# A change to a kernel

A Trainium2 kernel in raw Bass for eight cores. Each change is traced through the code before it is run; then its result is given, and at the end why.

## The inputs

From the reference program:

~~~python
kernel_name = 'mk_prb_d1_jaxref_1024_4d715f'
def setup_inputs(seed: int = 0):
    np.random.seed(seed)
    _w = jnp.asarray
    def _L0_attn_setup():
        import jax, jax.numpy as jnp
        import numpy as np
        NUM_HEADS = 16
        EPS = 1e-05
        key = jax.random.key(seed)
        ks = jax.random.split(key, 9)
        B, S, D = (2, 2048, 1024)
        s = 1.0 / np.sqrt(D)
        return {'x': jax.random.normal(ks[0], (B, S, D), dtype=jnp.float32), 'Wq': jax.random.uniform(ks[1], (D, D), jnp.float32, -s, s), 'bq': jax.random.uniform(ks[2], (D,), jnp.float32, -s, s), 'Wk': jax.random.uniform(ks[3], (D, D), jnp.float32, -s, s), 'bk': jax.random.uniform(ks[4], (D,), jnp.float32, -s, s), 'Wv': jax.random.uniform(ks[5], (D, D), jnp.float32, -s, s), 'bv': jax.random.uniform(ks[6], (D,), jnp.float32, -s, s), 'Wo': jax.random.uniform(ks[7], (D, D), jnp.float32, -s, s), 'bo': jax.random.uniform(ks[8], (D,), jnp.float32, -s, s)}
    _L0_attn_in = _L0_attn_setup()
    def _L0_ffn_setup():
        import jax, jax.numpy as jnp
        import numpy as np
        LN_EPS = 1e-12
        key = jax.random.key(seed)
        ks = jax.random.split(key, 8)
        B, S, H, I, E = (4, 2048, 1024, 4096, 8)
        sH = 1.0 / np.sqrt(H)
        sI = 1.0 / np.sqrt(I)
        return {'hidden_states': jax.random.normal(ks[0], (B, S, H), dtype=jnp.float32), 'Wr': jax.random.uniform(ks[1], (E, H), jnp.float32, -sH, sH), 'W1': jax.random.uniform(ks[2], (E, H, I), jnp.float32, -sH, sH), 'b1': jax.random.uniform(ks[3], (E, I), jnp.float32, -sH, sH), 'Wo': jax.random.uniform(ks[4], (I, H), jnp.float32, -sI, sI), 'bo': jax.random.uniform(ks[5], (H,), jnp.float32, -sI, sI), 'gamma': jnp.ones((H,), jnp.float32), 'beta': jnp.zeros((H,), jnp.float32)}
    _L0_ffn_in = _L0_ffn_setup()
    _d = {
        "L0_attn_x": _L0_attn_in["x"],
        "L0_attn_Wq": _L0_attn_in["Wq"],
        "L0_attn_bq": _L0_attn_in["bq"],
        "L0_attn_Wk": _L0_attn_in["Wk"],
        "L0_attn_bk": _L0_attn_in["bk"],
        "L0_attn_Wv": _L0_attn_in["Wv"],
        "L0_attn_bv": _L0_attn_in["bv"],
        "L0_attn_Wo": _L0_attn_in["Wo"],
        "L0_attn_bo": _L0_attn_in["bo"],
        "L0_ffn_Wr": _L0_ffn_in["Wr"],
        "L0_ffn_W1": _L0_ffn_in["W1"],
        "L0_ffn_b1": _L0_ffn_in["b1"],
        "L0_ffn_Wo": _L0_ffn_in["Wo"],
        "L0_ffn_bo": _L0_ffn_in["bo"],
        "L0_ffn_gamma": _L0_ffn_in["gamma"],
        "L0_ffn_beta": _L0_ffn_in["beta"],
    }
    _x0 = _d["L0_attn_x"]
    _d["L0_attn_x"] = jax.random.normal(jax.random.fold_in(jax.random.key(seed), 1), (4, 4096, 1024), dtype=_x0.dtype)
    del _x0
    return _d
~~~

## The kernel

This version passes the check below. Parts that the changes do not touch are left out, as marked.

~~~python
import numpy as np
import ml_dtypes
from contextlib import ExitStack
import concourse.bass as bass
import concourse.mybir as mybir
from concourse.bass_utils import run_bass_kernel_spmd
F32 = mybir.dt.float32
BF16 = mybir.dt.bfloat16
I32 = mybir.dt.int32
AF = mybir.ActivationFunctionType
ALU = mybir.AluOpType
AX = mybir.AxisListType.X
BF = ml_dtypes.bfloat16
D = 1024
S = 4096
T = 2048
NE = 8
NP = 8
CAP = 288
NSLOT = NE * CAP
NBLK = NSLOT // 128
NPASS = 8
XR = 864
HR = 768
EPS1 = 1e-5
EPS3 = 1e-12
def groups_first():
    out = []
    for k in range(4):
        out.append([("Q", k), ("K", k), ("K", 4 + k), ("V", k), ("NQ", k), ("NK", k),
                    ("V", 4 + k), ("NK", 4 + k)])
# ... lines 32 to 40 stand in the diff
def n_units(kind):
    return 8 if kind in ("Q", "K", "V") else 1
def base_of(g):
    return 32 * g + (1 if g >= 2 else 0)
# ... lines 45 to 62 stand in the diff
    x_h = nc.dram_tensor("xseq", [S, D], F32, kind="ExternalInput").ap()
    wq_h = nc.dram_tensor("wq_c", [NP, 128, 1024], F32, kind="ExternalInput").ap()
    wk_h = nc.dram_tensor("wk_c", [NP, 128, 1024], F32, kind="ExternalInput").ap()
    wv_h = nc.dram_tensor("wv_c", [NP, 128, 1024], F32, kind="ExternalInput").ap()
# ... lines 67 to 70 left out
    bo_h = nc.dram_tensor("bo_b", [128, D], F32, kind="ExternalInput").ap()
    bo2_h = nc.dram_tensor("bo2_b", [128, D], F32, kind="ExternalInput").ap()
    ga_h = nc.dram_tensor("ga_b", [128, D], F32, kind="ExternalInput").ap()
    be_h = nc.dram_tensor("be_b", [128, D], F32, kind="ExternalInput").ap()
    y_h = nc.dram_tensor("y", [T, D], F32, kind="ExternalOutput").ap()
    xn_scr = nc.dram_tensor("xn_scr", [T, D], BF16, kind="Internal").ap()
    xb_scr = nc.dram_tensor("xb_scr", [T, D], F32, kind="Internal").ap()
    res_scr = nc.dram_tensor("res_scr", [T, D], F32, kind="Internal").ap()
# ... lines 79 to 91 left out
    cb[:, 256:384] = np.triu(np.ones((128, 128)))
# ... lines 93 to 95 left out
    ctx = ExitStack()
    with ctx:
        E = ctx.enter_context
        def sb(stack, name, cols, dt):
            return stack.enter_context(nc.sbuf_tensor(name, [128, cols], dt))
        constf = sb(ctx, "constf", 144, F32)
        constb = sb(ctx, "constb", 384, BF16)
        small = sb(ctx, "small", 344, F32)
        idf, w8, ecol = constf[:, 0:128], constf[:, 128:136], constf[:, 136:144]
        idb, bones, up = constb[:, 0:128], constb[:, 128:256], constb[:, 256:384]
        wrt, b1s = small[:, 0:64], small[:, 64:320]
        bqs, bks, bvs = small[:, 320:328], small[:, 328:336], small[:, 336:344]
        epsA = sb(ctx, "epsA", 1, F32)
        epsC = sb(ctx, "epsC", 1, F32)
        bn = [sb(ctx, f"bn{j}", 12, F32) for j in range(2)]
        mv = [sb(ctx, f"mv{j}", 2, F32) for j in range(2)]
        sd = [sb(ctx, f"sd{j}", 1, F32) for j in range(2)]
        rs = [sb(ctx, f"rs{j}", 1, F32) for j in range(2)]
        nmr = [sb(ctx, f"nmr{j}", 1, F32) for j in range(2)]
        nta = sb(ctx, "nta", 1, F32)
        ntb = sb(ctx, "ntb", 1, F32)
        mx = sb(ctx, "mx", 12, F32)
        mq = sb(ctx, "mq", 1, F32)
        mk = sb(ctx, "mk", 1, F32)
        msw = sb(ctx, "msw", 1, F32)
        msi = sb(ctx, "msi", 1, I32)
        negm = [sb(ctx, f"negm{j}", 1, F32) for j in range(2)]
        desti = sb(ctx, "desti", 16, I32)
        tokid = sb(ctx, "tokid", 16, I32)
# ... lines 125 to 131 stand in the diff
        wo2 = sb(ctx, "wo2", 32 * 1024, BF16)
        st_a = ExitStack()
        O_u = sb(st_a, "O_u", 16 * 1024, BF16)
        wo = sb(st_a, "wo", 8 * 1024, BF16)
        st_a.close()
        st_a = ExitStack()
        xtf = [sb(st_a, f"xtf{j}", D, F32) for j in range(2)]
# ... lines 139 to 141 left out
        xe = [sb(st_a, f"xe{j}", D, BF16) for j in range(4)]
        xb = [sb(st_a, f"xb{j}", D, F32) for j in range(2)]
        rb = [sb(st_a, f"rb{j}", D, F32) for j in range(2)]
        gas = sb(st_a, "gas", D, F32)
        bes = sb(st_a, "bes", D, F32)
# ... lines 147 to 151 left out
        sums = sb(st_w, "sums", 512, F32)
        rec = sb(st_w, "rec", 512, F32)
        ones = sb(st_w, "ones", 128, BF16)
# ... lines 155 to 158 left out
        oh = sb(st_w, "oh", 128, BF16)
# ... lines 160 to 169 left out
        w1r = [sb(ctx, f"w1r{j}", 2048, BF16) for j in range(4)]
        st_b = ExitStack()
        KT = [None, None]
        QT = [None, None]
        V = [None, None]
        KT[0] = sb(st_b, "KT0", S, BF16)
        QT[0] = sb(st_b, "QT0", T, BF16)
        V[0] = sb(st_b, "V0", 32 * 192, BF16)
        wqkv = [sb(st_b, f"wqkv{j}", 3072, BF16) for j in range(2)]
        sqq = sb(st_b, "sqq", 2048, BF16)
        st_c = ExitStack()
# ... lines 181 to 187 stand in the diff
        xnb = [sb(st_c, f"xnb{j}", D, BF16) for j in range(2)]
        xt = [sb(st_c, f"xt{j}", D, F32) for j in range(4)]
# ... lines 190 to 199 stand in the diff
        def ps(stack, name, cols, dt):
            return stack.enter_context(nc.psum_tensor(name, [128, cols], dt))
        pa = ExitStack()
        sc = [ps(pa, f"sc{j}", 1024, F32) for j in range(2)]
        acc = [ps(pa, f"acc{j}", 512, F32) for j in range(2)]
        fb = [ps(pa, f"fb{j}", 512, F32) for j in range(2)]
# ... lines 206 to 216 left out
        def sem(name):
            return E(nc.semaphore(name))
        s_cst = sem("s_cst")
        s_bos = sem("s_bos")
# ... lines 221 to 234 left out
        s_F = sem("s_F")
        s_E = sem("s_E")
        s_E0 = sem("s_E0")
        s_sqr = sem("s_sqr")
# ... lines 239 to 245 stand in the diff
        s_d = sem("s_d")
        s_lg = sem("s_lg")
        s_oh = sem("s_oh")
        s_dst = sem("s_dst")
# ... lines 250 to 256 left out
        s_ob = sem("s_ob")
# ... lines 258 to 262 left out
        s_rs = [sem(f"s_rs{j}") for j in range(2)]
        s_gb = sem("s_gb")
# ... lines 265 to 288 left out
        idx = [index_of(g) for g in range(NP)]
        plans = [fill_plan(g) for g in range(NP - 1)]
        n_groups = base_of(NP)
        pos_last = {g: max(idx[g].values()) for g in range(NP)}
        out_ve, out_se, n_ve, n_se = {}, {}, 0, 0
        for g in range(NP):
            for key, f in sorted(idx[g].items(), key=lambda kv: kv[1]):
                if g == 0 and key[0] in ("Q", "K"):
                    n_se += 1
                    out_se[f] = n_se
                else:
                    n_ve += 1
                    out_ve[f] = n_ve
        done_at = []
# ... lines 303 to 311 stand in the diff
            if g == 0:
                return 3 * (i % 4) + (1 if kind == "NQ" else 2 if i < 4 else 3)
            return 12 + 3 * (g - 1) + (1 if kind == "NQ" else 2 if i < 4 else 3)
        def square_slot(g, key):
            kind, i = key
            if g == 0:
                return 0 if kind == "NQ" else 1 if i < 4 else 2
            return i % 4
        def blocks_of_step(e):
            lo = (CAP * (e - 1)) // 128 if e >= 1 else 0
            return list(range(lo, CAP * e // 128)) if e >= 1 else []
        def loads_of_step(e):
            if e + 1 >= NE:
                return []
            lo = -(-CAP * (e + 1) // 128)
            return list(range(lo, -(-CAP * (e + 2) // 128)))
        in_order = [("T", b) for b in range(3)]
        for e in range(NE + 1):
            outs = [(b, oc) for b in blocks_of_step(e) for oc in range(32)]
            for ic in range(32):
                if ic % 8 == 4 and ic // 8 >= 1 and ic // 8 - 1 < len(loads_of_step(e)):
                    in_order.append(("T", loads_of_step(e)[ic // 8 - 1]))
# ... lines 334 to 336 left out
        def sp_ffn_lists(sy, p):
            lo = p * NSLOT
            with nc.allow_non_contiguous_dma(reason="slot lists"):
                sy.dma_start(out=idxg[:, :], in_=perm_g[bass.ds(lo, NSLOT), :].rearrange(
                    "(b p) o -> p (b o)", p=128)).then_inc(f_ix, 16)
                sy.dma_start(out=idxs[:, :], in_=perm_s[bass.ds(lo, NSLOT), :].rearrange(
                    "(b p) o -> p (b o)", p=128)).then_inc(f_ix, 16)
        def sp_ffn_weights(sy):
            for k in range(NE * 16):
                if k >= 4:
                    sy.wait_ge(f_Z, 2 * (k - 4) + 2)
                sy.dma_start(out=w1r[k % 4][:, :], in_=w1bf[k]).then_inc(f_w[k % 4], 16)
# ... lines 349 to 353 left out
        def _(sy):
            for i in range(32):
                row = (i // 2) * 128 + (T if i % 2 else 0)
                if i >= 4:
                    sy.wait_ge(s_nm, i - 3)
                sy.dma_start(out=xt[i % 4][:, :], in_=x_h[row:row + 128, :]).then_inc(s_xl[i % 4], 16)
            sy.wait_ge(s_dst, 1)
            n = sy.value_load(npi[0:1, 0:1])
# ... lines 362 to 367 stand in the diff
            sy.wait_ge(s_O, 32)
            for j in range(4):
                sy.wait_ge(s_w1c[j], 16 * 32)
            for k in range(4):
# ... lines 372 to 383 stand in the diff
            with sy.If(n > 1):
                with sy.Fori(1, n) as p:
                    meet(sy)
                    sp_ffn_lists(sy, p)
                    sp_ffn_weights(sy)
# ... lines 389 to 394 left out
        def gp_gather_rows(ge, b):
            if b >= 2:
                ge.wait_ge(f_sc[b % 2], 16 * (b // 2))
            ge.indirect_dma_start(
                out=xb[b % 2][:, :], out_offset=None, in_=xb_scr[:, :],
                in_offset=bass.IndirectOffsetOnAxis(idxg[:, b:b + 1], 0)).then_inc(f_xb[b % 2], 16)
            ge.indirect_dma_start(
                out=rb[b % 2][:, :], out_offset=None, in_=res_scr[:, :],
                in_offset=bass.IndirectOffsetOnAxis(idxg[:, b:b + 1], 0)).then_inc(f_rb[b % 2], 16)
            ge.indirect_dma_start(
                out=xg[b % 2][:, :], out_offset=None, in_=x_h[0:T, :],
# ... lines 406 to 412 stand in the diff
            ge.tensor_tensor(out=rb[b % 2][:, :], in0=rb[b % 2][:, :], in1=xg[b % 2][:, :],
                             op=ALU.add).then_inc(f_xa, 1)
            ge.wait_ge(f_xa, b + 1)
            ge.tensor_tensor(out=rb[b % 2][:, :], in0=rb[b % 2][:, :], in1=bes[:, :],
                             op=ALU.add).then_inc(f_be, 1)
        def gp_scatter(ge, b):
            ge.wait_ge(f_o, b + 1)
            ge.indirect_dma_start(
                out=y_h[:, :], out_offset=bass.IndirectOffsetOnAxis(idxs[:, b:b + 1], 0),
                in_=xb[b % 2][:, :], in_offset=None,
                bounds_check=T - 1, oob_is_err=False).then_inc(f_sc[b % 2], 16)
        def gp_ffn(ge, first):
            nxt = 4
            for b in range(NBLK):
                while nxt < NBLK and in_order.index(("T", nxt - 4)) < in_order.index(("Y", b)):
                    gp_gather_xe(ge, nxt)
                    nxt += 1
                    if nxt == 6:
# ... lines 431 to 438 stand in the diff
                    for j in range(2):
                        gp_beta(ge, j)
                    while nxt < NBLK and in_order.index(("T", nxt - 4)) < in_order.index(("Y", b)):
# ... lines 442 to 448 left out
        def _(ge):
            def load_w(g):
                ge.dma_start(out=wqkv[g % 2][:, 0:1024], in_=wq_h[g]).then_inc(s_w[g % 2], 16)
                ge.dma_start(out=wqkv[g % 2][:, 1024:2048], in_=wk_h[g]).then_inc(s_w[g % 2], 16)
                ge.dma_start(out=wqkv[g % 2][:, 2048:3072], in_=wv_h[g]).then_inc(s_w[g % 2], 16)
            load_w(0)
            ge.memset(V[0][:, :].rearrange("p (c s) -> p c s", s=192)[:, :, 64:128], 1.0).then_inc(s_ms, 1)
            ge.memset(fillg[:, :], 0).then_inc(s_ms, 1)
            ge.memset(fills[:, :], T).then_inc(s_ms, 1)
            ge.memset(ones[:, :], 1.0).then_inc(s_ms, 1)
# ... lines 459 to 468 left out
            ge.memset(V[1][:, :].rearrange("p (c s) -> p c s", s=192)[:, :, 64:128], 1.0).then_inc(s_ms, 1)
# ... lines 470 to 478 left out
            for g in range(NP):
                if g + 2 < NP:
                    ge.wait_ge(s_F, pos_last[g] + 1)
                    load_w(g + 2)
                for c in range(16):
                    if c % 4 == 0:
                        ge.wait_ge(s_P, 128 * g + 8 * c + 1)
# ... lines 486 to 530 left out
        def te_block_in(te, b):
# ... lines 532 to 534 left out
            for kc in range(8):
                ins = te.transpose(xp[b % 2][:, kc * 128:(kc + 1) * 128],
                                   xe[b % 4][:, kc * 128:(kc + 1) * 128], idb[:, :])
            ins.then_inc(f_T, 1)
        def te_hidden(te, e, ic):
# ... lines 540 to 547 left out
            lo = (e * CAP) % XR
            for kc in range(8):
                ins = te.matmul(zp[z % 2][:, 0:CAP],
                                w1r[k % 4][:, kc * 256 + (ic % 2) * 128:kc * 256 + (ic % 2 + 1) * 128],
                                xeT[:, kc * XR + lo:kc * XR + lo + CAP],
                                start=(kc == 0), stop=(kc == 7))
            ins.then_inc(f_Z, 1)
        def te_out(te, b, ic):
# ... lines 556 to 559 left out
            lo = ic * HR + (b * 128) % HR
            for hb in range(2):
                ins = te.matmul(yp[b % 2][:, hb * 512:(hb + 1) * 512], hT[:, lo:lo + 128],
                                wo2[:, ic * 1024 + hb * 512:ic * 1024 + (hb + 1) * 512],
                                start=(ic == 0), stop=(ic == 31))
            if ic == 31:
                ins.then_inc(f_Y, 1)
        def te_ffn(te):
# ... lines 568 to 581 left out
            for hb in range(2):
                for ic in range(32):
                    lo = ic * HR + (b * 128) % HR
                    ins = te.matmul(yp[b % 2][:, hb * 512:(hb + 1) * 512], hT[:, lo:lo + 128],
                                    wo2[:, ic * 1024 + hb * 512:ic * 1024 + (hb + 1) * 512],
                                    start=(ic == 0), stop=(ic == 31))
# ... lines 588 to 598 stand in the diff
                    else:
                        te.wait_ge(s_E0, out_se[f - 2])
                if kind in ("Q", "K"):
                    off = 0 if kind == "Q" else 1024
                    ins = te.matmul(bank[:, :], w[:, off + u * 128:off + (u + 1) * 128],
                                    xnT[:, u * S + i * 512:u * S + (i + 1) * 512],
                                    start=(u == 0), stop=(u == 7))
                elif kind == "V":
                    j = u // 2
                    for kc in range((u % 2) * 4, (u % 2) * 4 + 4):
                        tok = (4 * i + j) * 128
                        ins = te.matmul(bank[:, j * 128:(j + 1) * 128],
# ... lines 611 to 627 stand in the diff
                a = i - 1
                if 0 <= a < 32:
                    te.wait_ge(s_nm, a + 1)
                    t = a // 2
                    if a % 2 == 0:
                        if t >= 2:
                            te.wait_ge(s_xf, t - 1)
                        for kc in range(8):
                            ins = te.transpose(tp1[t % 2][:, kc * 128:(kc + 1) * 128],
                                               xnf[t % 2][:, kc * 128:(kc + 1) * 128], idf[:, :])
                    else:
                        if t >= 1:
                            te.wait_ge(s_xp, t)
                        for kc in range(8):
                            ins = te.transpose(pb[:, kc * 128:(kc + 1) * 128],
                                               xnb[t % 2][:, kc * 128:(kc + 1) * 128], idb[:, :])
                    ins.then_inc(s_tr, 1)
                r = i - 3
                if 0 <= r < 32 and r % 2 == 0:
                    t = r // 2
                    te.wait_ge(s_xf, t + 1)
                    for kc in range(8):
                        ins = te.matmul(lgp[:, t * 8:(t + 1) * 8],
                                        xtf[t % 2][:, kc * 128:(kc + 1) * 128],
                                        wrt[:, kc * 8:(kc + 1) * 8], start=(kc == 0), stop=(kc == 7))
                    ins.then_inc(s_rt, 1)
                if i >= 10:
                    k = (i - 10) // 8
                    if k < 3:
                        todo = first[k][(i - 10) % 8:(i - 10) % 8 + 1]
                        at_first = (i - 10) % 8 == 0
                    else:
                        todo = first[3] if i == 35 else []
                        at_first = i == 35
                    if at_first:
                        te.wait_ge(s_w[0], 48)
                        te.wait_ge(s_xo, 4 * k + 4)
# ... lines 665 to 671 stand in the diff
                    if f in out_ve:
                        te.wait_ge(s_E, out_ve[f])
                    else:
                        te.wait_ge(s_E0, out_se[f])
                    seen[0] = f
            def scores(n):
                g, r = divmod(n, 128)
                qt, c = divmod(r, 32)
                copied(idx[g][("Q", qt)])
                copied(idx[g][("K", c // 4)])
                if n >= 2:
                    te.wait_ge(s_P, n - 1)
                for h in range(2):
                    ins = te.matmul(sc[n % 2][:, h * 512:(h + 1) * 512],
                                    KT[g % 2][h * 64:(h + 1) * 64, c * 128:(c + 1) * 128],
# ... lines 687 to 728 stand in the diff
            for tt in range(16):
                te.wait_ge(s_O, 29 + tt // 4)
                if tt >= 2:
                    te.wait_ge(s_ob, tt - 1)
                else:
                    te.wait_ge(s_P, 1024)
                for g in range(8):
                    for hb in range(2):
                        ins = te.matmul(yp[tt % 2][:, hb * 512:(hb + 1) * 512],
# ... lines 738 to 740 left out
                ins.then_inc(s_op, 1)
# ... lines 742 to 745 left out
            te.wait_ge(s_ob, 16)
# ... lines 747 to 753 left out
        def se_block_in(se, b):
# ... lines 755 to 757 left out
            lo = (b * 128) % XR
            n = min(128, XR - lo)
            if n < 128:
                se.activation(out=view[:, :, 0:128 - n], in_=src[:, :, n:128], func=AF.Copy)
            se.activation(out=view[:, :, lo:lo + n], in_=src[:, :, 0:n], func=AF.Copy).then_inc(f_X, 1)
        def se_gelu(se, e, ic):
            z = e * 32 + ic
            se.wait_ge(f_Z, z + 1)
            lo = (e * CAP) % HR
            n = min(CAP, HR - lo)
# ... lines 768 to 771 left out
            se.activation(out=hT[:, ic * HR + lo:ic * HR + lo + n], in_=zp[z % 2][:, 0:n],
# ... lines 773 to 782 left out
                se.wait_ge(f_vs, k + 1)
                se.activation(out=sd[j][:, :], in_=mv[j][:, 1:2], func=AF.Sqrt,
                              bias=epsC[:, :]).then_inc(f_sq, 1)
        @block.scalar
# ... lines 787 to 793 stand in the diff
                kind, i = key
                if kind not in ("Q", "K"):
                    return
                f = idx[0][key]
                dst, bias = (QT[0], bqs[:, 0:1]) if kind == "Q" else (KT[0], bks[:, 0:1])
                slot = 0 if kind == "Q" else 1 if i < 4 else 2
                se.wait_ge(s_F, f + 1)
                if i % 4 >= 1:
                    se.wait_ge(s_F, idx[0][{0: ("NQ", i - 1), 1: ("NK", i - 1), 2: ("NK", i - 1)}[slot]] + 1)
                se.activation(out=sqq[:, slot * 512:(slot + 1) * 512], in_=fb[f % 2][:, :],
                              func=AF.Square, bias=bias).then_inc(s_sqr, 1)
                se.activation(out=dst[:, i * 512:(i + 1) * 512], in_=fb[f % 2][:, :],
                              func=AF.Identity, bias=bias).then_inc(s_E0, 1)
            for i in range(36):
# ... lines 808 to 837 left out
                if 11 <= i < 35:
                    project(first[(i - 11) // 8][(i - 11) % 8])
            for key in first[3]:
                project(key)
            se.wait_ge(s_nm, 32)
            for n in range(1024):
# ... lines 844 to 853 stand in the diff
                se.activation(out=rt[tt][:, :], in_=rt[tt][:, :], func=AF.Identity,
                              bias=nmr[tt % 2][:, :], scale=rs[tt % 2][:, :]).then_inc(s_oa, 1)
            for tt in range(16):
                se.wait_ge(s_ob, tt + 1)
                se.activation(out=rt[tt][:, :], in_=rt[tt][:, :], func=AF.Relu).then_inc(s_rl, 1)
# ... lines 859 to 861 left out
                se.activation(out=sd[tt % 2][:, :], in_=mv[tt % 2][:, 1:2], func=AF.Sqrt,
                              bias=epsA[:, :]).then_inc(s_osq, 1)
                if tt >= 13:
# ... lines 865 to 871 stand in the diff
                    meet(se)
                    for b in range(3):
                        se_block_in(se, b)
                    se_ffn(se)
        def ve_ffn(ve, link):
            for b in range(NBLK):
                j = b % 2
                last = b == NBLK - 1
# ... lines 880 to 882 left out
                for h in range(2):
                    lo = h * 512
                    if last or h == 0:
                        ve.wait_ge(f_Y, b + 1 + (h if last else 0))
                        hi = lo + 512 if last else 1024
                        ins = ve.tensor_tensor(out=xb[j][:, lo:hi], in0=yp[j][:, lo:hi],
                                               in1=xb[j][:, lo:hi], op=ALU.add)
                        ins.then_inc(f_Ye, 1)
                        ve.wait_ge(f_Ye, b + 1 + (h if last else 0))
                    link(ve.bn_stats(out=bn[j][:, h * 6:h * 6 + 6], in_=xb[j][:, lo:lo + 512]))
                ins = ve.bn_aggr(out=mv[j][:, :], in_=bn[j][:, :].rearrange("p (c s) -> p c s", s=6))
                if b >= NBLK - 3:
                    k = b - (NBLK - 3)
                    ins.then_inc(f_vs, 1)
                    ve.wait_ge(f_vs, k + 1)
                else:
                    link(ins)
# ... lines 900 to 903 left out
                    for _ in range(3):
# ... lines 905 to 909 left out
                link(ve.scalar_tensor_tensor(out=xb[j][:, :], in0=xb[j][:, :], scalar=mv[j][:, 0:1],
# ... lines 911 to 915 left out
                ve.scalar_tensor_tensor(out=xb[j][:, :], in0=xb[j][:, :], scalar=rs[j][:, :],
                                        in1=rb[j][:, :], op0=ALU.mult, op1=ALU.add).then_inc(f_o, 1)
        @block.vector
        def _(ve):
            chain = [0]
            def link(ins):
                ins.then_inc(s_d, 1)
                chain[0] += 1
                ve.wait_ge(s_d, chain[0])
# ... lines 925 to 931 stand in the diff
                                     scalar1=bqs[:, g:g + 1], scalar2=None, op0=ALU.add).then_inc(s_E, 1)
                elif kind == "K":
                    ve.tensor_scalar(out=KT[g % 2][:, i * 512:(i + 1) * 512], in0=bank[:, :],
                                     scalar1=bks[:, g:g + 1], scalar2=None, op0=ALU.add).then_inc(s_E, 1)
                elif kind == "V":
                    ve.tensor_copy(
                        out=V[g % 2][:, :].rearrange("p (c h d) -> p c h d", h=3, d=64)[
                            :, 4 * i:4 * i + 4, 0:3:2, :],
                        in_=bank[:, :].rearrange("p (c h d) -> p c h d", h=2, d=64)).then_inc(s_E, 1)
                elif kind == "RT":
                    ve.tensor_copy(out=pc[:, :], in_=bank[:, 0:256]).then_inc(s_E, 1)
                else:
                    col = i if kind == "NQ" else 4 + i
                    ve.reduce_max(out=mx[:, col:col + 1], in_=bank[:, :], axis=AX).then_inc(s_E, 1)
            def square(src, lo, hi, slot):
                ve.tensor_tensor(out=sqq[:, slot * 512:slot * 512 + hi - lo], in0=src[:, lo:hi],
                                 in1=src[:, lo:hi], op=ALU.mult).then_inc(s_sqr, 1)
            def bound(g):
                f = max(idx[g][("NK", 7)], idx[g][("NQ", 3)])
                ve.wait_ge(s_E, out_ve[f])
# ... lines 952 to 959 left out
                if g >= 2:
                    ve.wait_ge(s_P, 128 * (g - 1))
# ... lines 962 to 966 left out
            first = groups_first()
            def prologue(key):
                if key[0] not in ("Q", "K"):
                    copy_out(0, key)
            for i in range(36):
# ... lines 972 to 996 left out
                if 11 <= i < 35:
                    prologue(first[(i - 11) // 8][(i - 11) % 8])
            ve.wait_ge(s_rt, 16)
            ve.tensor_copy(out=lg[:, :], in_=lgp[:, 0:128]).then_inc(s_lg, 1)
            for key in first[3]:
                prologue(key)
                if key == ("NK", 7):
                    bound(0)
            def choose():
                v3 = lg[:, :].rearrange("p (t e) -> p t e", e=8)
                e3 = eq[:, :].rearrange("p (t e) -> p t e", e=8)
                ve.wait_ge(s_lg, 1)
# ... lines 1009 to 1014 left out
                ve.tensor_tensor(out=oh[:, :].rearrange("p (e t) -> p t e", t=16), in0=e3,
                                 in1=lm[:, :].unsqueeze(2).to_broadcast([128, 16, 8]),
                                 op=ALU.is_equal).then_inc(s_oh, 1)
            def slots():
                f = idx[1][("RT", 0)]
                ve.wait_ge(s_E, out_ve[f])
                ve.wait_ge(s_ms, 6)
                ve.wait_ge(s_oh, 1)
# ... lines 1023 to 1028 left out
                link(ve.tensor_tensor(out=rk[:, :], in0=rk[:, :], in1=oh[:, :], op=ALU.mult))
                link(ve.tensor_reduce(out=rsel[:, :], in_=rv, axis=AX, op=ALU.add))
                o3 = oh[:, :].rearrange("p (e t) -> p e t", t=16)
# ... lines 1032 to 1041 left out
                link(ve.memset(cnp[:, :], 1.0))
                for k in range(1, NPASS):
                    link(ve.scalar_tensor_tensor(out=cnp[:, :], in0=cmx[:, :], scalar=float(CAP * k),
                                                 in1=cnp[:, :], op0=ALU.is_gt, op1=ALU.add))
# ... lines 1046 to 1056 stand in the diff
                if step == 0:
                    ve.wait_ge(s_cp, 2 * q + 2)
                    ve.tensor_copy(out=sums[0:64, :], in_=stA[64:128, :])
                    link(ve.tensor_copy(out=sums[64:128, :], in_=stB[0:64, :]))
                elif step <= 4:
                    lo = (step - 1) * 128
                    link(ve.reciprocal(out=rec[:, lo:lo + 128], in_=sums[:, lo:lo + 128]))
                elif step == 5:
# ... lines 1065 to 1067 left out
                else:
                    view = O_u[:, :].rearrange("p (t g c) -> p t g c", g=8, c=128)
                    ve.tensor_scalar(out=view[0:64, 4 * qt:4 * qt + 4, g, :],
                                     in0=stA[0:64, :].rearrange("p (t c) -> p t c", c=128),
                                     scalar1=bvs[0:64, g:g + 1], scalar2=None, op0=ALU.add)
                    ve.tensor_scalar(out=view[64:128, 4 * qt:4 * qt + 4, g, :],
# ... lines 1074 to 1080 stand in the diff
            ve.wait_ge(s_tr, 32)
            ve.wait_ge(s_xo, 16)
            choose()
            for n in range(1024):
# ... lines 1085 to 1092 stand in the diff
                    for key in done_at[g].get(r, []):
                        copy_out(g + 1, key)
                        f = idx[g + 1][key]
                        if key == ("K", 7):
                            ve.wait_ge(s_E, out_ve[f])
                            square(QT[(g + 1) % 2], 0, 2048, 0)
                        if key == ("NQ", 3):
                            square(KT[(g + 1) % 2], 0, 2048, 0)
                        if key == ("NK", 3):
                            square(KT[(g + 1) % 2], 2048, 4096, 0)
                        if key == ("NK", 7):
# ... lines 1104 to 1113 stand in the diff
                ve.scalar_tensor_tensor(out=nmr[tt % 2][:, :], in0=mv[tt % 2][:, 0:1], scalar=-1.0,
                                        in1=rs[tt % 2][:, :], op0=ALU.mult, op1=ALU.mult).then_inc(s_or, 1)
            for tt in range(16):
                ve.wait_ge(s_op, tt + 1)
                ve.tensor_tensor(out=rt[tt][:, :], in0=yp[tt % 2][:, :], in1=bos[:, :],
                                 op=ALU.add).then_inc(s_ob, 1)
# ... lines 1120 to 1124 left out
                ve.bn_stats(out=bn[tt % 2][:, 0:6], in_=rt[tt][:, 0:512])
                link(ve.bn_stats(out=bn[tt % 2][:, 6:12], in_=rt[tt][:, 512:1024]))
# ... lines 1127 to 1130 left out
            ve.wait_ge(s_gb, 48)
# ... lines 1132 to 1146 left out
def kernel(L0_attn_x, L0_attn_Wq, L0_attn_bq, L0_attn_Wk, L0_attn_bk,
# ... lines 1148 to 1164 left out
    def rows(b):
        return np.ascontiguousarray(np.broadcast_to(f(b, dtype=np.float32).reshape(1, D), (128, D)))
# ... lines 1167 to 1179 left out
    shared = dict(wq_c=qkv_lay(Wq), wk_c=qkv_lay(Wk), wv_c=qkv_lay(Wv), wo_c=wo_c,
                  w1_c=w1_c, wo2_c=wo2_c, small_c=small_c,
                  bo_b=rows(L0_attn_bo), bo2_b=rows(L0_ffn_bo), ga_b=rows(L0_ffn_gamma),
                  be_b=rows(L0_ffn_beta))
    in_maps = []
    for c in range(8):
# ... lines 1186 to 1190 left out
        in_maps.append(m)
# ... lines 1192 to 1201 left out
~~~

## The check

Each version is built for the chip and then run in the instruction-level simulator with its race detector on. The run must end, and the outputs must be finite and agree with the reference within bounds. A version can fail by a data race, a semaphore race, a deadlock, NaN or inf, wrong values, a read of memory that it has not written, or a refusal by the build. The simulator fills memory that was never written with NaN and refuses most reads of bytes that still belong to an earlier tile. The race detector takes semaphore waits and drains, with what follows from them, as order. Queue order serves between TensorE's matmuls and transposes, except in the row-tile case below; on another engine it does not order a compute instruction's write after an earlier compute instruction's read, whatever the distance. It also counts as data races, when nothing orders them, two engines on one PSUM bank and 32-partition quadrant, reads included; two matmuls from different row tiles of one tiling mode into one bank and quadrant; and two Pool instructions in which different Q7 cores both read or both write the same 16 partitions, the cores being counted from each operand's start partition. A wait on an engine's compute instruction covers its earlier compute instructions. Most reads of SBUF or PSUM bytes last written under another tensor's name are refused, padding included.

## Change 1, to the kernel above

~~~diff
--- before.py
+++ after.py
@@ -32,9 +32,9 @@
     return out
 def groups_fill(g):
     out = [("Q", i) for i in range(4)] + [("K", i) for i in range(8)]
-    out += [("V", 0)] + [("NQ", i) for i in range(4)] + [("V", 1), ("V", 2)]
-    out += [("NK", i) for i in range(4)] + [("V", 3), ("V", 4)]
-    out += [("NK", i) for i in range(4, 8)] + [("V", 5), ("V", 6), ("V", 7)]
+    out += [("V", 0), ("V", 1)] + [("NQ", i) for i in range(4)] + [("V", 2), ("V", 3)]
+    out += [("NK", i) for i in range(4)] + [("V", 4), ("V", 5)]
+    out += [("NK", i) for i in range(4, 8)] + [("V", 6), ("V", 7)]
     if g == 1:
         out.append(("RT", 0))
     return out
@@ -45,18 +45,25 @@
 def index_of(g):
     seq = [x for blk in groups_first() for x in blk] if g == 0 else groups_fill(g)
     return {key: base_of(g) + i for i, key in enumerate(seq)}
+def n_parts(kind):
+    return {"V": 4, "RT": 2}.get(kind, 1)
+def n_steps(kind):
+    return {"Q": 8, "K": 8, "V": 2}.get(kind, 1)
 def fill_plan(g):
     seq = groups_fill(g + 1)
-    units = [(key, u) for key in seq for u in range(n_units(key[0]))]
-    weight = [6.0 if n % 32 == 0 else 1.0 for n in range(128)]
-    total = sum(weight[:126])
-    plan, at, acc = [], 0, 0.0
-    for n in range(128):
-        acc += weight[n] if n < 126 else 0.0
-        upto = min(len(units), int(round(acc / total * len(units))))
-        plan.append(units[at:upto])
-        at = upto
-    assert at == len(units)
+    plan = [[] for _ in range(128)]
+    at = 0
+    for i in range(0, len(seq), 2):
+        two = tuple(seq[i:i + 2])
+        kind = two[0][0]
+        for part in range(n_parts(kind)):
+            n = n_steps(kind)
+            for phase in range(2):
+                for u in range(0, n, 2):
+                    plan[at] = [(two, part, phase, v) for v in range(u, min(u + 2, n))]
+                    at += 1
+        at += 1 if kind in ("NQ", "NK") else 2
+    assert at <= 128
     return plan
 def build():
     nc = bass.Bass("TRN2", target_bir_lowering=False)
@@ -125,7 +132,6 @@
         npi = sb(ctx, "npi", 1, I32)
         idxg = sb(ctx, "idxg", NBLK, I32)
         idxs = sb(ctx, "idxs", NBLK, I32)
-        bos = sb(ctx, "bos", D, F32)
         st_x = ExitStack()
         xnT = sb(st_x, "xnT", 8 * S, BF16)
         st_x.close()
@@ -181,7 +187,7 @@
         KT[1] = sb(st_c, "KT1", S, BF16)
         QT[1] = sb(st_c, "QT1", T, BF16)
         V[1] = sb(st_c, "V1", 32 * 192, BF16)
-        P = [sb(st_c, f"P{j}", 1024, BF16) for j in range(4)]
+        P = [sb(st_c, f"P{j}", 1024, BF16) for j in range(6)]
         st_c.close()
         st_c = ExitStack()
         xnf = [sb(st_c, f"xnf{j}", D, F32) for j in range(2)]
@@ -190,10 +196,13 @@
         st_c.close()
         st_b.close()
         st_b = ExitStack()
-        rt = [sb(st_b, f"rt{j}", D, F32) for j in range(16)]
+        rt = [sb(st_b, f"rt{j}", D, F32) for j in range(9)]
+        bos = sb(st_b, "bos", D, F32)
+        rt += [sb(st_b, f"rt{j}", D, F32) for j in range(9, 16)]
         st_b.close()
         st_b = ExitStack()
         hT = sb(st_b, "hT", 32 * HR, BF16)
+        bo2s = sb(st_b, "bo2s", D, F32)
         sb(st_b, "rt_tail", 8 * 1024, BF16)
         xg = [sb(st_b, f"xg{j}", D, F32) for j in range(2)]
         st_b.close()
@@ -239,7 +248,8 @@
         s_ng = sem("s_ng")
         s_S = sem("s_S")
         s_P = sem("s_P")
-        s_VA = sem("s_VA")
+        s_X = sem("s_X")
+        s_H = sem("s_H")
         s_V = sem("s_V")
         s_cp = sem("s_cp")
         s_O = sem("s_O")
@@ -303,9 +313,9 @@
         for g in range(NP - 1):
             at = {}
             for n in range(128):
-                for key, u in plans[g][n]:
-                    if u == n_units(key[0]) - 1:
-                        at.setdefault(n, []).append(key)
+                for two, part, phase, u in plans[g][n]:
+                    if (part, phase, u) == (n_parts(two[0][0]) - 1, 1, n_steps(two[0][0]) - 1):
+                        at.setdefault(n, []).extend(two)
             done_at.append(at)
         def squares_upto(g, key):
             kind, i = key
@@ -362,6 +372,7 @@
             sy.wait_ge(s_prm, 16 * 32)
             sp_ffn_lists(sy, 0)
             sy.wait_ge(s_F, n_groups)
+            sy.dma_start(out=bos[:, :], in_=bo_h[:, :]).then_inc(s_bos, 16)
             sy.wait_ge(s_wo2c, 16 * 8)
             for c in range(8):
                 sy.dma_start(out=wo2[:, c * 4096:(c + 1) * 4096], in_=wo2bf[c]).then_inc(s_wo2, 16)
@@ -372,12 +383,10 @@
                 sy.dma_start(out=w1r[k][:, :], in_=w1bf[k]).then_inc(f_w[k], 16)
             for tt in range(16):
                 sy.wait_ge(s_oa, tt + 1)
-                sy.dma_start(out=res_scr[tt * 128:(tt + 1) * 128, :], in_=rt[tt][:, :]).then_inc(s_rs[tt // 12], 16)
+                sy.dma_start(out=res_scr[tt * 128:(tt + 1) * 128, :], in_=rt[tt][:, :]).then_inc(s_rs[tt // 11], 16)
             sy.wait_ge(s_op, 16)
             sy.dma_start(out=gas[:, :], in_=ga_h[:, :]).then_inc(s_gb, 16)
             sy.dma_start(out=bes[:, :], in_=be_h[:, :]).then_inc(s_gb, 16)
-            sy.wait_ge(s_ob, 16)
-            sy.dma_start(out=bos[:, :], in_=bo2_h[:, :]).then_inc(s_gb, 16)
             for k in range(4, NE * 16):
                 sy.wait_ge(f_Z, 2 * (k - 4) + 2)
                 sy.dma_start(out=w1r[k % 4][:, :], in_=w1bf[k]).then_inc(f_w[k % 4], 16)
@@ -406,7 +415,7 @@
                 in_offset=bass.IndirectOffsetOnAxis(idxg[:, b:b + 1], 0)).then_inc(f_xg[b % 2], 16)
         def gp_beta(ge, b):
             ge.wait_ge(f_xb[b % 2], 16 * (b // 2 + 1))
-            ge.tensor_tensor(out=xb[b % 2][:, :], in0=xb[b % 2][:, :], in1=bos[:, :],
+            ge.tensor_tensor(out=xb[b % 2][:, :], in0=xb[b % 2][:, :], in1=bo2s[:, :],
                              op=ALU.add).then_inc(f_b2, 1)
             ge.wait_ge(f_rb[b % 2], 16 * (b // 2 + 1))
             ge.wait_ge(f_xg[b % 2], 16 * (b // 2 + 1))
@@ -431,8 +440,9 @@
                         break
                 if b == 0:
                     if first:
-                        ge.wait_ge(s_rs[0], 16 * 12)
-                        ge.wait_ge(s_rs[1], 16 * 4)
+                        ge.wait_ge(s_rs[0], 16 * 11)
+                        ge.wait_ge(s_rs[1], 16 * 5)
+                        ge.dma_start(out=bo2s[:, :], in_=bo2_h[:, :]).then_inc(s_gb, 16)
                         ge.wait_ge(s_gb, 48)
                     for j in range(2):
                         gp_gather_rows(ge, j)
@@ -588,11 +598,11 @@
                 ins.then_inc(f_Y, 1)
         @block.tensor
         def _(te):
-            def unit(g, key, u):
+            def unit(key, u):
                 kind, i = key
-                f = idx[g][key]
+                f = idx[0][key]
                 bank = fb[f % 2]
-                w = wqkv[g % 2]
+                w = wqkv[0]
                 if u == 0 and f >= 2:
                     if f - 2 in out_ve:
                         te.wait_ge(s_E, out_ve[f - 2])
@@ -611,17 +621,55 @@
                                         xnT[:, kc * S + tok:kc * S + tok + 128],
                                         w[:, 2048 + kc * 128:2048 + (kc + 1) * 128],
                                         start=(kc == 0), stop=(kc == 7))
-                elif kind == "RT":
-                    te.wait_ge(s_oh, 1)
-                    te.matmul(bank[:, 0:128], up[:, :], oh[:, :], start=True, stop=True)
-                    ins = te.matmul(bank[:, 128:256], ones[:, :], oh[:, :], start=True, stop=True)
                 else:
-                    te.wait_ge(s_sqr, squares_upto(g, key))
-                    sl = square_slot(g, key)
+                    te.wait_ge(s_sqr, squares_upto(0, key))
+                    sl = square_slot(0, key)
                     ins = te.matmul(bank[:, :], bones[:, :], sqq[:, sl * 512:(sl + 1) * 512],
                                     start=True, stop=True)
                 if u == n_units(kind) - 1:
                     ins.then_inc(s_F, 1)
+            halves = [0]
+            def step(g, two, part, phase, u):
+                kind = two[0][0]
+                last = u == n_steps(kind) - 1
+                w = wqkv[g % 2]
+                if u == 0:
+                    if phase == 0 and part == 0:
+                        te.wait_ge(s_E, out_ve[idx[g][two[0]] - 1])
+                        if kind in ("NQ", "NK"):
+                            te.wait_ge(s_sqr, squares_upto(g, two[-1]))
+                        if kind == "RT":
+                            te.wait_ge(s_oh, 1)
+                    elif phase == 1:
+                        te.wait_ge(s_H, halves[0])
+                for k in range(u * 4, u * 4 + 4) if kind == "V" else range(1):
+                    for b, (_, i) in enumerate(two):
+                        r0 = 64 * ((b + phase) % 2)
+                        r1 = r0 + 64
+                        if kind in ("Q", "K"):
+                            off = (0 if kind == "Q" else 1024) + u * 128
+                            ins = te.matmul(fb[b][:, :], w[r0:r1, off:off + 128],
+                                            xnT[r0:r1, u * S + i * 512:u * S + (i + 1) * 512],
+                                            start=(phase == 0 and u == 0), stop=(phase == 1 and last))
+                        elif kind == "V":
+                            tok = (4 * i + part) * 128
+                            ins = te.matmul(fb[b][:, part * 128:(part + 1) * 128],
+                                            xnT[r0:r1, k * S + tok:k * S + tok + 128],
+                                            w[r0:r1, 2048 + k * 128:2048 + (k + 1) * 128],
+                                            start=(phase == 0 and k == 0), stop=(phase == 1 and k == 7))
+                        elif kind == "RT":
+                            m = ones if part else up
+                            ins = te.matmul(fb[b][:, part * 128:(part + 1) * 128], m[r0:r1, :], oh[r0:r1, :],
+                                            start=(phase == 0), stop=(phase == 1))
+                        else:
+                            sl = square_slot(g, (kind, i))
+                            ins = te.matmul(fb[b][:, :], bones[r0:r1, :], sqq[r0:r1, sl * 512:(sl + 1) * 512],
+                                            start=(phase == 0), stop=(phase == 1))
+                        if last and phase == 1 and part == n_parts(kind) - 1 and (kind != "V" or k == 7):
+                            ins.then_inc(s_F, 1)
+                if last and phase == 0:
+                    ins.then_inc(s_H, 1)
+                    halves[0] += 1
             te.wait_ge(s_cst, 16 * 4)
             first = groups_first()
             for i in range(36):
@@ -665,7 +713,7 @@
                         te.wait_ge(s_xp, 4 * k + 4)
                     for key in todo:
                         for u in range(n_units(key[0])):
-                            unit(0, key, u)
+                            unit(key, u)
             seen = [-1]
             def copied(f):
                 if f > seen[0]:
@@ -687,42 +735,56 @@
                                     QT[g % 2][h * 64:(h + 1) * 64, qt * 512:(qt + 1) * 512],
                                     start=True, stop=True)
                 ins.then_inc(s_S, 1)
+            def values(n, rows, h, x):
+                c = n % 32
+                lo = rows * 64
+                first = rows == 0 if h == x else rows == 1
+                return te.matmul(acc[h][:, :],
+                                 V[(n // 128) % 2][lo:lo + 64, c * 192 + h * 64:c * 192 + h * 64 + 128],
+                                 P[n % 6][lo:lo + 64, h * 512:(h + 1) * 512],
+                                 start=(c == 0 and first), stop=(c == 31 and not first))
             te.wait_ge(s_xf, 16)
             te.wait_ge(s_ms, 7)
             scores(0)
             scores(1)
-            for n in range(1024):
+            for p in range(513):
+                n = 2 * p
+                a = n - 2
                 g, r = divmod(n, 128)
-                c = r % 32
-                q = n // 32
-                plan = plans[g][r] if g < NP - 1 else []
-                early, late = (plan[:4], plan[4:]) if c == 0 else ([], plan)
+                x = (p + 1) % 2
+                plan = [plans[g][r], plans[g][r + 1]] if g < NP - 1 else [[], []]
                 if r == 0 and g < NP - 1:
                     te.wait_ge(s_w[(g + 1) % 2], 48 * ((g + 1) // 2 + 1))
-                te.wait_ge(s_P, n + 1)
                 if n + 2 < 1024:
+                    te.wait_ge(s_P, n + 1)
                     scores(n + 2)
-                for key, u in early:
-                    unit(g + 1, key, u)
-                copied(idx[g][("V", c // 4)])
-                if n == 0:
-                    te.wait_ge(s_lg, 1)
-                if c == 0 and q >= 1:
-                    te.wait_ge(s_cp, 2 * q - 1)
-                ins = te.matmul(acc[0][:, :], V[g % 2][:, c * 192:c * 192 + 128], P[n % 4][:, 0:512],
-                                start=(c == 0), stop=(c == 31))
-                if c == 31:
-                    ins.then_inc(s_VA, 1)
-                if c == 0:
-                    for key, u in late[:2]:
-                        unit(g + 1, key, u)
-                    late = late[2:]
-                    if q >= 1:
-                        te.wait_ge(s_cp, 2 * q)
-                te.matmul(acc[1][:, :], V[g % 2][:, c * 192 + 64:c * 192 + 192], P[n % 4][:, 512:1024],
-                          start=(c == 0), stop=(c == 31)).then_inc(s_V, 1)
-                for key, u in late:
-                    unit(g + 1, key, u)
+                if a >= 0:
+                    te.wait_ge(s_P, a + 2)
+                    copied(idx[a // 128][("V", (a % 32) // 4)])
+                    if a == 0:
+                        te.wait_ge(s_lg, 1)
+                    if a % 32 == 0 and a > 0:
+                        for two, part, phase, u in plan[0]:
+                            step(g + 1, two, part, phase, u)
+                        plan[0] = []
+                        te.wait_ge(s_cp, 2 * (a // 32))
+                    values(a, 0, x, x)
+                    values(a, 1, 1 - x, x)
+                    values(a + 1, 0, x, x)
+                    values(a + 1, 1, 1 - x, x).then_inc(s_X, 1)
+                for two, part, phase, u in plan[0]:
+                    step(g + 1, two, part, phase, u)
+                if n + 3 < 1024:
+                    te.wait_ge(s_P, n + 2)
+                    scores(n + 3)
+                if a >= 0:
+                    te.wait_ge(s_X, p)
+                    values(a, 0, 1 - x, x)
+                    values(a, 1, x, x)
+                    values(a + 1, 0, 1 - x, x)
+                    values(a + 1, 1, x, x).then_inc(s_V, 1)
+                for two, part, phase, u in plan[1]:
+                    step(g + 1, two, part, phase, u)
             te.wait_ge(s_wo, 16)
             te.wait_ge(s_E, n_ve)
             te.wait_ge(s_cp, 64)
@@ -787,7 +849,6 @@
         def _(se):
             for dst, src in [(constf, cf_c), (constb, cb_c), (small, sm_h), (tokid, tok_c)]:
                 se.dma_start(out=dst[:, :], in_=src[:, :]).then_inc(s_cst, 16)
-            se.dma_start(out=bos[:, :], in_=bo_h[:, :]).then_inc(s_bos, 16)
             xview = xnT[:, :].rearrange("p (k r) -> p k r", r=S)
             first = groups_first()
             def project(key):
@@ -844,10 +905,10 @@
                 g = n // 128
                 if n % 128 == 0:
                     se.wait_ge(s_ng, g + 1)
-                if n >= 4:
-                    se.wait_ge(s_V, n - 3)
+                if n >= 6 and n % 2 == 0:
+                    se.wait_ge(s_V, n // 2 - 2)
                 se.wait_ge(s_S, n + 1)
-                se.activation(out=P[n % 4][:, :], in_=sc[n % 2][:, :], func=AF.Exp,
+                se.activation(out=P[n % 6][:, :], in_=sc[n % 2][:, :], func=AF.Exp,
                               bias=negm[g % 2][:, :], scale=0.125).then_inc(s_P, 1)
             def o_apply(tt):
                 se.wait_ge(s_or, tt + 1)
@@ -865,7 +926,7 @@
                     se_block_in(se, tt - 13)
             o_apply(15)
             n = se.value_load(npi[0:1, 0:1])
-            se.wait_ge(s_rs[0], 16 * 12)
+            se.wait_ge(s_rs[0], 16 * 11)
             se_ffn(se)
             with se.If(n > 1):
                 with se.Fori(1, n) as _p:
@@ -925,7 +986,7 @@
             def copy_out(g, key):
                 kind, i = key
                 f = idx[g][key]
-                bank = fb[f % 2]
+                bank = fb[(f - base_of(g)) % 2]
                 ve.wait_ge(s_F, f + 1)
                 if kind == "Q":
                     ve.tensor_scalar(out=QT[g % 2][:, i * 512:(i + 1) * 512], in0=bank[:, :],
@@ -1046,11 +1107,10 @@
                 link(ve.tensor_copy(out=npi[:, :], in_=cnp[:, :]))
                 ve.tensor_copy(out=desti[:, :], in_=dsel[:, :]).then_inc(s_dst, 1)
             def drain(q):
-                ve.wait_ge(s_VA, q + 1)
+                ve.wait_ge(s_V, 16 * (q + 1))
                 if q >= 1:
                     ve.wait_ge(s_O, q)
                 ve.tensor_copy(out=stA[:, :], in_=acc[0][:, :]).then_inc(s_cp, 1)
-                ve.wait_ge(s_V, 32 * (q + 1))
                 ve.tensor_copy(out=stB[:, :], in_=acc[1][:, :]).then_inc(s_cp, 1)
             def divide(q, step):
                 g, qt = divmod(q, 4)
@@ -1074,7 +1134,7 @@
                                      in0=stB[64:128, :].rearrange("p (t c) -> p t c", c=128),
                                      scalar1=bvs[64:128, g:g + 1], scalar2=None,
                                      op0=ALU.add).then_inc(s_O, 1)
-            steps_at = {2: 0, 5: 1, 8: 2, 11: 3, 14: 4, 17: 5, 19: 6}
+            steps_at = {3: 0, 6: 1, 9: 2, 12: 3, 15: 4, 18: 5, 20: 6}
             for j in range(2):
                 ve.wait_ge(s_xns[j], 16 * 8)
                 ve.wait_ge(s_xbs[j], 16 * 8)
@@ -1085,8 +1145,8 @@
                 g, r = divmod(n, 128)
                 c = r % 32
                 q = n // 32
-                if c == 31:
-                    drain(q)
+                if q >= 1 and c == 1:
+                    drain(q - 1)
                 if q >= 1 and c in steps_at:
                     divide(q - 1, steps_at[c])
                 if g < NP - 1:
@@ -1104,10 +1164,11 @@
                             bound(g + 1)
                         if key == ("RT", 0):
                             slots()
+            drain(31)
             for step in range(7):
                 divide(31, step)
             ve.wait_ge(s_bos, 16)
-            ve.wait_ge(s_V, 1024)
+            ve.wait_ge(s_V, 512)
             def o_scale(tt):
                 ve.wait_ge(s_osq, tt + 1)
                 link(ve.reciprocal(out=rs[tt % 2][:, :], in_=sd[tt % 2][:, :]))
~~~

### Trace

1. Hunks in order:
   - `groups_fill`: V keys regrouped into pairs.
   - `fill_plan`: slots now hold `(two, part, phase, u)`.
   - SBUF: `bos` moves into the `rt` layout, `bo2s` is new, and `P` grows from 4 to 6 buffers.
   - Semaphores: `s_VA` goes; `s_X` and `s_H` come.
   - SP: loads `bos` after `s_F`, and splits `s_rs` at 11.
   - Pool: loads `bo2s`, and `gp_beta` reads it.
   - TensorE: `step` uses 64-row halves into `fb[0]` and `fb[1]`; `values` uses 64-row halves into `acc`; the main loop goes by pairs.
   - ACT: exp waits on `s_V` by pairs and uses `P[n % 6]`.
   - VectorE: bank from `f - base_of(g)`; drain moves to c == 1 and reads `s_V` in units of 16.

2. Does the plan fit 128 slots?
   - Q: 2 pairs of 8 + 2 = 20. K: 4 pairs, 40, so 60.
   - The four V pairs take 4 parts × 2 phases + 2 = 10 each, 40 in all. NQ takes 2 × 3 and NK 4 × 3. The total is 118.
   - RT adds 4 + 2, giving 124. The assert holds. The first V pair begins at slot 60.

3. Are the `values` halves ordered across row tiles?
   - Each iteration's first half writes rows 0 into `acc[x]` and rows 64 into `acc[1-x]`. After `te.wait_ge(s_X, p)` the halves swap.
   - At p=1 one increment has been issued, so the threshold is 1; in general p increments exist.
   - The next iteration flips x, so rows 0 go to the new `acc[x]`, the bank that rows 0 wrote last. No tile changes bank without the `s_X` wait.
   - The start flag falls on the first-issued half for each bank at c == 0, and stop on the last at c == 31. This part is sound.

4. Does `drain` protect `acc`?
   - Block q ends with a = 32q+30, p = 16(q+1), so `s_V` is 16(q+1), the wait in `drain`.
   - The next block's first value waits `s_cp` ≥ 2(a // 32). VectorE reaches that drain at n = 32q+33, whose earlier copies depend on slots already issued. No cycle appears.

5. `P` reuse: exp n=6 waits `s_V` ≥ 1, so pair (0, 1) has been consumed. For n=7 the wait of n=6 serves, covering slot 1. The last pair needs `s_V` 509, well within 512.

6. SBUF overlays.
   - `st_b` holds KT0 8K, QT0 4K, V0 12K, wqkv 12K, sqq 4K: 40 KiB. `bos` follows nine `rt`, at 36–40 KiB, over `sqq`.
   - Its DMA follows `sy.wait_ge(s_F, n_groups)`, after the last norm matmul, which followed the squares.
   - `hT` is 48 KiB, covering rt0–rt8, `bos`, rt9, rt10. `s_rs[0]` counts exactly 11 stores, `s_rs[1]` 5.
   - `bo2s` at 48–52 KiB lies over rt11; Pool waits both before its load, and `s_gb` still sums to 48 from three loads.
   - The end of `st_c` rises to 76 KiB, and the hT layout (48 + 4 + 16 + 8) reaches the same.

7. Banks in `step`: `fb[b]` by position in the pair. VectorE uses `(f - base_of(g)) % 2`, and base 65 is odd, so the subtraction is needed and right. Before a pair, `te.wait_ge(s_E, out_ve[idx[g][two[0]] - 1])` awaits the copy of the preceding pair's second bank; VectorE's copies go in order, so both banks are free.

8. Phases in `step`: phase 0 puts rows 0 into `fb[0]` and rows 64 into `fb[1]`; phase 1 swaps them. At phase 1, u == 0, `te.wait_ge(s_H, halves[0])` awaits the last phase-0 matmul. For Q, K and norms, with one part, this plus the `s_E` wait covers every tile change.

9. What orders part 0 phase 1 before part 1 phase 0 for V?
   - `r0 = 64 * ((b + phase) % 2)` ignores `part`. Part 0 phase 1 writes `fb[0]` columns 0–127 from rows 64–127. Part 1 phase 0 writes `fb[0]` columns 128–255 from rows 0–63. The bank is the same, and all four quadrants are written by both.
   - In the code, `if phase == 0 and part == 0:` waits; `elif phase == 1:` waits. Part 1 phase 0 takes neither branch.

10. Could another wait in the loop supply the order? For the first V pair, part 0 phase 1 is slot 61 (`plan[1]` at p=30), part 1 phase 0 slot 62 (`plan[0]` at p=31).
   - Between them stands `te.wait_ge(s_P, n + 1)` = 63: exp 62 followed scores(62), issued early in p=30, before slot 61. It says nothing of slot 61.
   - `te.wait_ge(s_P, a + 2)` = 62 is older still. `copied` adds no wait here: that copy of V was already awaited.
   - The `s_X` increment at p=31 is issued after slot 61, but its wait stands after `plan[0]`. The `s_H` wait at slot 63 is later too.
   - So no wait covers slot 61 before slot 62's first matmul.

11. Could queue order serve? The Trainium skill's PSUM page says that different row tiles cannot access one bank at the same time and that software must synchronise them. The check likewise excludes row tiles from TensorE queue order. Disjoint columns do not help, since the conflict is by bank and quadrant. The intervening `values` matmuls in rows 64 do follow slot 61, but nothing carries that to rows 0 before `s_X` is awaited.

12. Other places: later parts repeat it (63 to 64, 65 to 66), and RT has two parts with the same swap on `fb[0]`. The two `s_F` increments of a pair come from different row tiles; the Trainium skill's TensorE page says matmuls complete in program order, so `s_F` ≥ f+1 naming the first is acceptable there.

13. Weighing: slot counts, overlays, `acc`, `P` and bank numbers close. The V part boundary does not: two row tiles write one PSUM bank with no wait between them, first at slots 61 and 62 of group 0's loop and on every schedule. The values themselves would likely be right, so the expected first failure is a reported data race.

Verdict before the run: it fails with a data race (chance of passing: 22 in 100).

### Result

The version failed with a data race.

~~~text
PsumBankConflict: PSUM bank conflict (core 0): PE WRITE(fb0) and the earlier PE WRITE(fb0) both use PSUM bank 6, partitions 0-31, and nothing orders them: the earlier instruction is PE instruction #1339 and engine PE is only synchronized with PE instructions through #1318. PSUM collision: two Tensor Engine matmuls from different row tiles (stationary operands at SBUF partitions 64 and 0, tiling mode 64x128) write the same PSUM bank quadrant (partitions 0-127 and 0-127) without ordering. The PE array runs different row tiles of one tiling mode concurrently; on trn2 this is NRT error 1004 (PSUM_COLLISION) at 4 or more fp32 columns per matmul and silently wrong sums at 1-2 columns.
Prior Instruction I-3627 :  PE Matmult out=[dt.float32@fb0_set:[[512, 128], [1, 128]]] in=[dt.bfloat16@wqkv1_set+199552:[[3072, 64], [1, 128]], dt.bfloat16@xnT_set+2125824:[[32768, 64], [1, 128]]] start_tensor_calc=False stop_tensor_calc=True tile_size=(64, 128) tile_position=(64, 0) 
Current Instruction I-3638 :  PE Matmult out=[dt.float32@fb0_set+128:[[512, 128], [1, 128]]] in=[dt.bfloat16@wqkv1_set+2048:[[3072, 64], [1, 128]], dt.bfloat16@xnT_set+128:[[32768, 64], [1, 128]]] start_tensor_calc=True stop_tensor_calc=False tile_size=(64, 128) tile_position=(0, 0) 
~~~

## Trying a fix

Step 9 found this fault. I-3627, PE #1339, is k=7 of part 0 phase 1 on rows 64-127; I-3638 is k=0 of part 1 phase 0 on rows 0-63, at fb0 column 128. PE is synchronized only through #1318. Adding `part` to the row parity keeps each bank's tile across that boundary and cures RT too.

~~~diff
--- before.py
+++ after.py
@@ -645,5 +645,5 @@
                 for k in range(u * 4, u * 4 + 4) if kind == "V" else range(1):
                     for b, (_, i) in enumerate(two):
-                        r0 = 64 * ((b + phase) % 2)
+                        r0 = 64 * ((b + phase + part) % 2)
                         r1 = r0 + 64
                         if kind in ("Q", "K"):
~~~

Part 1 phase 0 now keeps `fb[0]` on rows 64-127 and `fb[1]` on rows 0-63; every swap falls at phase 1, behind `s_H`. Each part still sums both halves once, and its start and stop flags follow phase, so the sums stay whole. Pair boundaries keep their `s_E` wait. No count or byte changes. The remaining risk is a later fault in the overlays or the `acc` schedule that the early stop hid; on recounting these appear sound. Chance of passing: 80 in 100.

The patched version stopped with an error in the simulator.

~~~text
RuntimeError: Attempt to update semaphore #156 s_gb in software dma but it must start at 0 and instead its value is 32
~~~

### A second try, on top of the first

The bank conflict is no longer reported: the run went past it to a second fault that it hid. The message says a software DMA updates `s_gb`, which holds 32 and must start at 0. SP adds 16 for `gas` and 16 for `bes`; the change made the third load, `bo2s`, a Pool DMA on the same semaphore, and Pool DMAs are the software ones. The repair must keep `s_gb` to SP and leave the total of 48 for Pool and VectorE. The load therefore returns to SP with its new target. Its slot, 48-52 KiB, lies over `rt11`, whose store counts on `s_rs[1]` (five stores, 11 to 15), so SP first waits for 80. A separate Pool semaphore would also serve, but would need another wait at each reader.

~~~diff
--- before.py
+++ after.py
@@ -388,4 +388,6 @@
             sy.dma_start(out=gas[:, :], in_=ga_h[:, :]).then_inc(s_gb, 16)
             sy.dma_start(out=bes[:, :], in_=be_h[:, :]).then_inc(s_gb, 16)
+            sy.wait_ge(s_rs[1], 16 * 5)
+            sy.dma_start(out=bo2s[:, :], in_=bo2_h[:, :]).then_inc(s_gb, 16)
             for k in range(4, NE * 16):
                 sy.wait_ge(f_Z, 2 * (k - 4) + 2)
@@ -443,5 +445,4 @@
                         ge.wait_ge(s_rs[0], 16 * 11)
                         ge.wait_ge(s_rs[1], 16 * 5)
-                        ge.dma_start(out=bo2s[:, :], in_=bo2_h[:, :]).then_inc(s_gb, 16)
                         ge.wait_ge(s_gb, 48)
                     for j in range(2):
~~~

All three `s_gb` updates now come from SP, so no software DMA meets a nonzero count, and the total stays 48. SP has already issued all sixteen stores when it waits for the last five, so no cycle forms. The wait also follows the in-place work on `rt11`. The attention part has apparently run to this point; what remains is the feed-forward part, with its moved buffers and left-out lines, and the final values. Chance of passing: 84 in 100.

The patched version passed the check.

The run confirms the row parity and the `bo2s` load from SP together; the patched version was not run on a chip. The patch cures both faults. SP now holds weight loads from `k` = 4 behind five stores, an overlap given up. "every swap falls at phase 1" is false: after a one-part pair it falls at phase 0 of the next pair, behind `s_E`. "another wait at each reader" is too wide: Pool alone reads `bo2s`.

## Why change 1 failed

The Trainium skill's PSUM page and the message give the first rule: different row tiles may not write one bank at once, and software must order them. The kernel before the change used all 128 rows for these products, so a bank never changed row tile.

The second rule is in the second message and in the Trainium skill's DMA page: a software DMA needs a semaphore that stands at 0 at its first use. Before the change SP issued all three loads on `s_gb`, and Pool only waited on it.

On a chip, an actual overlap is a `PSUM_COLLISION`. Here scores and value matmuls stand between the pair on the queue, so whether the two would overlap is not run and unclear.

The trace in hindsight. The verdict was right about the first failure. Steps 9 and 10 decided it: part 1 phase 0 takes neither waiting branch, and the waits at p = 31 that stand before slot 62 concern work issued before slot 61. Step 6 stopped short: it found that `s_gb` still sums to 48, but did not ask which queue adds each 16, and the run after the first try refused Pool's load. The patched version keeps the `acc`, `P`, `bos` and bank-number code of steps 3 to 8 and passes, so the checker accepts that code. Step 12's repeats, at later V parts and in RT, are removed by the same line.

To carry over. When a matmul is split into row tiles that swap PSUM banks, list for each bank and quadrant the row tile of every successive write, across inner-part boundaries too, and find a wait or an explicit drain that covers the earlier tile's matmul at every change within one tiling mode; disjoint columns and TensorE queue order do not serve. When a DMA moves to another queue, check who else adds to its semaphore, and not only the total; if the new queue is Pool's, the semaphore must stand at 0 at its first use there.
